# A change to a kernel

A Trainium2 kernel in raw Bass. Each change is traced through the code before it is run; then its result is given, and at the end why.

## The inputs

From the reference program:

~~~python
kernel_name = 'mk_decoder_postln_d1_seqx_r8_180b69'
~~~

The reference program's inputs, by name, type and shape:

~~~text
x: float32 [4, 256, 256]
ctx_2048: float32 [4, 256, 256]
L0_attn_W_K: float32 [16, 128, 256]
L0_attn_W_Q: float32 [16, 128, 256]
L0_attn_W_V: float32 [16, 128, 256]
L0_attn_W_O: float32 [256, 2048]
L0_xattn_q_w: float32 [256, 256]
L0_xattn_q_b: float32 [256]
L0_xattn_k_w: float32 [256, 256]
L0_xattn_k_b: float32 [256]
L0_xattn_v_w: float32 [256, 256]
L0_xattn_v_b: float32 [256]
L0_xattn_k_img_w: float32 [256, 256]
L0_xattn_k_img_b: float32 [256]
L0_xattn_v_img_w: float32 [256, 256]
L0_xattn_v_img_b: float32 [256]
L0_xattn_o_w: float32 [256, 256]
L0_xattn_o_b: float32 [256]
L0_xattn_norm_q_w: float32 [256]
L0_xattn_norm_k_w: float32 [256]
L0_xattn_norm_k_img_w: float32 [256]
L0_ffn_gate_w: float32 [256, 8]
L0_ffn_gate_b: float32 [8]
L0_ffn_w1: float32 [8, 256, 1024]
L0_ffn_b1: float32 [8, 1024]
L0_ffn_w2: float32 [8, 1024, 256]
L0_ffn_b2: float32 [8, 256]
~~~

## The kernel

This version passes the check below. Parts that the changes do not touch are left out, as marked.

~~~python
import concourse.bass as bass
from concourse import mybir
from contextlib import ExitStack
def build_decoder_layer(nc, xT_d, x_d, w_attn_d, ctxT_d, w_x_d, qb_d, kb_d, vb_d, ob_d, nq_d, nk_d,
                        gate_w_d, gate_b_d, w1_d, b1_d, w2_d, b2_d, xs_d, ys_d, out_d):
    f32 = mybir.dt.float32
    f32r = mybir.dt.float32r
    bf16 = mybir.dt.bfloat16
    u32 = mybir.dt.uint32
    i32 = mybir.dt.int32
    ALU = mybir.AluOpType
    ACT = mybir.ActivationFunctionType
    AX = mybir.AxisListType
    P = 128
    D = 256
    DC = D // P
    B = x_d.shape[1] // 2
    TT = x_d.shape[1]
    N = TT * P
    S = N // B
    PAIRS = w_attn_d.shape[0]
    H = 2 * PAIRS
    DH = P
    STEPS = H * B
    XH = 16
    XD = D // XH
    ITEMS = XH * B
    E = w1_d.shape[0]
    F = w1_d.shape[3]
    FC = F // P
    SCALE = float(DH) ** -0.5
    XSCALE = float(XD) ** -0.5
    MASKED = 1e10 * SCALE
    LN_EPS = 1e-5
    RMS_EPS = 1e-6
    PART = 512
    BIG = 3.0e38
    RSQRT_SEED = 1597463007.0
    AWAY = 4.0 * E * N
    CAP = N
    ctx = ExitStack()
    with ctx:
        def sem(name):
            return ctx.enter_context(nc.semaphore(name))
        def sb(stack, name, shape, dt=f32):
            return stack.enter_context(nc.sbuf_tensor(name, shape, dt))
# ... lines 47 to 49 left out
        mv = sb(ctx, "mv", [P, TT, 2])
        rstd = sb(ctx, "rstd", [P, TT])
        shift = sb(ctx, "shift", [P, TT])
        warm = sb(ctx, "warm", [P, 1])
        nt_a = sb(ctx, "nt_a", [P, TT])
        nt_b = sb(ctx, "nt_b", [P, TT])
        nt_c = sb(ctx, "nt_c", [P, TT])
        eps_ln = sb(ctx, "eps_ln", [P, 1])
        eps_rms = sb(ctx, "eps_rms", [P, 1])
        kss = sb(ctx, "kss", [P, TT])
        qss = sb(ctx, "qss", [P, TT])
        krs = sb(ctx, "krs", [P, TT])
        qrs = sb(ctx, "qrs", [P, TT])
        ctxT = sb(ctx, "ctxT", [P, DC, N])
        w_x = sb(ctx, "w_x", [P, 4, DC, D])
# ... lines 65 to 83 left out
        before = sb(ctx, "before", [P, P], bf16)
# ... lines 85 to 107 left out
        QT = [sb(s1, f"QT{i}", [P, N]) for i in range(2)]
        KT = [sb(s1, f"KT{i}", [P, N]) for i in range(2)]
        V = sb(s1, "V", [P, TT, 2 * DH])
        Sm = [sb(s1, f"Sm{i}", [P, 384]) for i in range(2)]
        Pr = [sb(s1, f"Pr{i}", [P, 384]) for i in range(2)]
        PT = [sb(s1, f"PT{i}", [P, 384]) for i in range(2)]
# ... lines 114 to 121 left out
        QA = [sb(s2, f"QA{i}", [P, XH // 2, S], f32r) for i in range(2)]
        QB = [sb(s2, f"QB{i}", [P, XH // 2, S], f32r) for i in range(2)]
# ... lines 124 to 131 left out
        XK = [XK0, XK1]
# ... lines 133 to 155 left out
        bank = [ctx.enter_context(nc.psum_tensor(f"bank{i}", [P, 512], f32)) for i in range(8)]
# ... lines 157 to 163 left out
        ps_xt = bank[6:8]
        names = """x_in0 x_in1 acc_in wqk_in0 wqk_in1 wv_in wo_in misc_in
            x0_written slots_zeroed
            zeroed ident_ready mask_ready x_split wqk_hi_ready wqk_split wv_hi_ready wv_split wo_hi_ready wo_split
            qk_done qk_evac v_done v_evac s_done s_masked exp_done rinv_ready p_norm pt_done pt_evac
            pv_done zhi_ready zlo_ready o_done o_added chain
            x1_ready xt_done xt_evac
            xk_done xv_done k_ready k_ss v_ready q_done q_ready q_ss
            pool_step krs_ready stats_ready rstd_ready weights_ready stack_ready stk_done stk_evac_act stk_evac_dve qzero_ready vzero_ready vd_ready
            xs_done xmax_ready xexp_done xrinv_ready xp_norm xpt_done xpt_evac xpv_done xz_evac
            xo_done xbias_ready xo_added
            x2_ready x2t_done x2t_evac g_in g_done sub_ready gexp_done sel_ready rank_done rank_read slots_ready cum_ready
            xs_written w_in0 w_in1 b2_in xg_in xgt_done xgt_ready h_done h_gelu h_hi_ready h_split w2_hi_ready w2_split y_done y_evac y_stored
            ylo_in yhi_in0 yhi_in1 yhi_in2 yhi_in3 yhi_in4 yhi_in5 yhi_in6 yhi_in7 var_ready root_ready factors_ready out_ready out_written""".split()
        s = {n: sem(n) for n in names}
        block = ctx.enter_context(nc.Block())
        def pairs_loop(eng, body):
            body(0, first_pair=True)
            with eng.Fori(1, PAIRS - 1) as p:
                body(p)
            body(PAIRS - 1, last_pair=True)
        ROUNDS = [(0, TT - 2), (TT - 2, TT)]
        H_PARTS = (0, 3, 6)
        NP = len(H_PARTS)
        STACK_AT = (6, 7, 8, 9, 11, 12, 13, 14)
# ... lines 189 to 200 left out
        def _(sp):
            half = N // 2
            sp.dma_start(xT_raw[:, :, 0:half], xT_d[:, :, 0:half]).then_inc(s["x_in0"], 16)
            sp.dma_start(w_raw[:, 0, :], w_attn_d[0, :, 0, :]).then_inc(s["wqk_in0"], 16)
            sp.dma_start(xT_raw[:, :, half:N], xT_d[:, :, half:N]).then_inc(s["x_in1"], 16)
            sp.dma_start(w_raw[:, 2, :], w_attn_d[0, :, 2, :]).then_inc(s["wv_in"], 16)
            sp.dma_start(w_raw[:, 1, :], w_attn_d[0, :, 1, :]).then_inc(s["wqk_in1"], 16)
# ... lines 208 to 214 left out
            sp.dma_start(w_raw[:, 1, :], w_attn_d[1, :, 1, :]).then_inc(s["wqk_in1"], 16)
            sp.dma_start(ctxT[:, :, :], ctxT_d).then_inc(s["misc_in"], 16)
            sp.dma_start(w_x[:, :, :, :], w_x_d).then_inc(s["misc_in"], 16)
            sp.dma_start(vb_col[:, :], vb_d).then_inc(s["misc_in"], 16)
            for n, row in enumerate((qb_d, kb_d, ob_d, nq_d, nk_d)):
                sp.dma_start(rows_bc[:, n, :], row.partition_broadcast(P)).then_inc(s["misc_in"], 16)
            sp.dma_start(gate_w[:, :, :], gate_w_d).then_inc(s["g_in"], 16)
            sp.dma_start(gate_b[:, :], gate_b_d.partition_broadcast(P)).then_inc(s["g_in"], 16)
# ... lines 223 to 270 left out
        def _(pool):
# ... lines 272 to 300 left out
            def split(part, hi, lo, hi_sem, hi_count, done):
                pool.nop(nofuse=True)
                g.tensor_copy(hi[:, :], w_raw[:, part, :]).then_inc(hi_sem, 1)
                pool.wait_ge(hi_sem, hi_count)
                g.tensor_tensor(lo[:, :], w_raw[:, part, :], hi[:, :].bitcast(f32), ALU.subtract).then_inc(done, 1)
            def split_wo(p, first_pair=False):
                pool.wait_ge(s["wo_in"], 16 * p + 16)
                if not first_pair:
                    pool.wait_ge(s["o_done"], TT * p)
                split(3, wo_hi, wo_lo, s["wo_hi_ready"], p + 1, s["wo_split"])
# ... lines 311 to 334 left out
            def stepped(ins):
                pool_steps[0] += 1
                ins.then_inc(s["pool_step"], 1)
                pool.wait_ge(s["pool_step"], pool_steps[0])
            def stack_make(u):
                b, k, j = u // 4, u // 2 % 2, u % 2
                t = 2 * b + j
                src, r = (k_tok, krs) if k == 0 else (q_tok, qrs)
                pool.wait_ge(s["krs_ready"], 1)
                if u >= 1:
                    pool.wait_ge(s["stack_ready"], u)
                stepped(g.tensor_scalar(kn[:, :], src[:, t, :], r[:, t:t + 1], None, ALU.mult))
                stepped(g.tensor_tensor(kn[:, :], kn[:, :], rows_bc[:, 4 - k, :], ALU.mult))
                if u >= 2:
                    pool.wait_ge(s["stk_done"], 2 * u - 2)
                hi, lo, whole = stack_parts(u, kn)
                stepped(g.tensor_copy(hi, whole))
                g.tensor_tensor(lo, whole, hi.bitcast(f32), ALU.subtract).then_inc(s["stack_ready"], 1)
            def rsqrt(dst, src, scale, eps, a, z):
                x, xh, y, t = nt_a[:, a:z], nt_c[:, a:z], dst[:, a:z], nt_b[:, a:z]
                stepped(g.tensor_scalar(x, src, scale, eps, ALU.mult, ALU.add))
                stepped(g.tensor_scalar(xh, x, -0.5, None, ALU.mult))
                stepped(g.tensor_scalar(y.bitcast(i32), x.bitcast(i32), -0.5, RSQRT_SEED, ALU.mult, ALU.add))
                for _ in range(3):
                    stepped(g.tensor_tensor(t, y, y, ALU.mult))
                    stepped(g.tensor_tensor(t, t, xh, ALU.mult))
                    stepped(g.tensor_scalar(t, t, 1.5, None, ALU.add))
                    stepped(g.tensor_tensor(y, y, t, ALU.mult))
            def q_scale(a, z):
                pool.wait_ge(s["q_ss"], z)
                rsqrt(qrs, qss[:, a:z], 1.0 / D, RMS_EPS, a, z)
                stepped(g.tensor_scalar(qrs[:, a:z], qrs[:, a:z], XSCALE, None, ALU.mult))
            stack_make(0)
            stack_make(1)
            pool.wait_ge(s["o_added"], STEPS)
            for i in range(2):
                g.memset(Vd[i][:, :, :, :], 0.0).then_inc(s["vzero_ready"], 1)
            pool.wait_ge(s["vzero_ready"], 2)
            def v_blocks(b):
                if b >= 2:
                    pool.wait_ge(s["xpv_done"], XH * (b - 1))
                pool.wait_ge(s["v_ready"], 2 * b + 2)
                for kc in range(2):
                    for u in range(2):
                        blocks = Vd[b % 2][:, kc, 8 * u:8 * u + 8, :].rearrange("p h n -> p (h n)")
                        diag = bass.AP(blocks.tensor, blocks.offset, [blocks.ap[0], [P + XD, 8], [1, XD]])
                        src = v_tok[:, 2 * b + kc, u * P:(u + 1) * P].rearrange("p (h d) -> p h d", h=8)
                        g.tensor_copy(diag, src).then_inc(s["vd_ready"], 1)
# ... lines 383 to 399 left out
            pool.wait_ge(s["stats_ready"], 1)
            rsqrt(rstd, mv[:, 0:TT - 2, 1], 1.0, LN_EPS, 0, TT - 2)
            pool.sem_inc(s["rstd_ready"], 1)
            pool.wait_ge(s["slots_zeroed"], 16 * (2 * E - 1))
# ... lines 404 to 431 left out
        def o_bank(p, t):
            return ps_v if isinstance(p, int) and p == PAIRS - 1 and t >= 3 and t % 2 == 1 else ps_o
        def stack_reads(n):
            batch, m = n // 8, n % 8
            return (6 * batch + (m // 2 + 1 if m < 4 else m - 1), 6 * batch + ((m + 1) // 2 if m < 4 else m - 1))
        @block.tensor
        def _(pe):
            mm = nc.tensor.matmul
            def three(out, lh, ll, rh, rl, start, stop):
                mm(out, lh, rh, start=start, stop=False)
                mm(out, lh, rl, start=False, stop=False)
                return mm(out, ll, rh, start=False, stop=stop)
# ... lines 444 to 475 left out
            def transposes(i, buf, fill=False):
                pe.wait_ge(s["p_norm"], i + 1)
                if not fill:
                    pe.wait_ge(s["pt_evac"], i)
                for k in range(3):
                    last = nc.tensor.transpose(ps_t[:, k * P:(k + 1) * P], Pr[buf][:, k * P:(k + 1) * P], ident[:, :])
                last.then_inc(s["pt_done"], 1)
            def pv(p, st, fill=False):
                hh, b = st // B, st % B
                i = 8 * p + st
                pe.wait_ge(s["v_evac"], TT * p + 2 * b + 2)
                pe.wait_ge(s["pt_evac"], i + 1)
                if not fill:
                    pe.wait_ge(s["zlo_ready"], i)
                mm(ps_z[:, 0:S], V[:, 2 * b, hh * DH:(hh + 1) * DH], PT[st % 2][:, 0:S], start=True, stop=False)
                mm(ps_z[:, P:S], V[:, 2 * b + 1, hh * DH:(hh + 1) * DH], PT[st % 2][:, S:S + P],
                   start=False, stop=True).then_inc(s["pv_done"], 1)
            def o_unit(p, t, fill=False):
                if t == 0:
                    pe.wait_ge(s["wo_split"], p + 1)
                pe.wait_ge(s["zlo_ready"], 8 * p + 5 + t // 2)
                ps = o_bank(p, t)
                if isinstance(p, int) and p == PAIRS - 1 and t >= 3:
                    pe.wait_ge(s["k_ready"], TT)
                    pe.wait_ge(s["o_added"], TT * p + t - 1)
                elif not fill:
                    pe.wait_ge(s["o_added"], TT * p + t)
                for hh in range(2):
                    last = three(ps[:, 0:D], z_hi[:, hh, t * P:(t + 1) * P], z_lo[:, hh, t * P:(t + 1) * P],
                                 wo_hi[:, hh * D:(hh + 1) * D], wo_lo[:, hh * D:(hh + 1) * D], hh == 0, hh == 1)
                last.then_inc(s["o_done"], 1)
            def xk_unit(t):
                pe.wait_ge(s["misc_in"], 16 * 8)
                pe.wait_ge(s["v_evac"], TT * PAIRS)
                if t >= 1:
                    pe.wait_ge(s["k_ready"], t)
                for c in range(DC):
                    last = mm(ps_v[:, 0:D], ctxT[:, c, t * P:(t + 1) * P], w_x[:, 1, c, :],
                              start=c == 0, stop=c == DC - 1)
                last.then_inc(s["xk_done"], 1)
            def xv_unit(t):
                pe.wait_ge(s["qk_evac"], 4 * H)
                if t >= 2:
                    pe.wait_ge(s["v_ready"], t - 1)
                for c in range(DC):
                    last = mm(ps_qk[t % 2][:, 0:D], ctxT[:, c, t * P:(t + 1) * P], w_x[:, 2, c, :],
                              start=c == 0, stop=c == DC - 1)
                last.then_inc(s["xv_done"], 1)
# ... lines 524 to 549 left out
                        v_unit(*v_tiles[1])
                    if last_pair and 2 <= st < 6:
                        xk_unit(2 * (st - 2) + 1)
                    if o_tiles:
                        o_unit(*o_tiles[1])
                    if started:
                        pv(prev_p, prev, fill=first_pair and st == 1)
            pe.wait_ge(s["x_split"], 2)
            for u in range(2):
                qk_unit(0, 0, u, fill=True)
            pe.wait_ge(s["x_split"], 4)
            for u in range(2, 4):
                qk_unit(0, 0, u)
            for t in range(4):
                v_unit(0, t, fill=True)
            pe.wait_ge(s["ident_ready"], 7)
            pairs_loop(pe, attend)
            transposes(STEPS - 1, 1)
            def stack_half(n):
                u, q = n // 2, n % 2
                pe.wait_ge(s["stack_ready"], u + 1)
                if n < 2:
                    pe.wait_ge(s["v_ready"], TT)
                else:
                    pe.wait_ge(s["stk_evac_act"], stack_reads(n - 2)[0])
                    if n > 2:
                        pe.wait_ge(s["stk_evac_dve"], stack_reads(n - 2)[1])
                for hp in range(4 * q, 4 * q + 4):
                    last = nc.tensor.transpose(ps_stack[q][:, (hp % 4) * P:(hp % 4 + 1) * P],
                                               stack[u % 2][:, 2 * hp:2 * hp + 2, :]
                                               .rearrange("p a n -> p (a n)").bitcast(f32), ident[:, :])
                last.then_inc(s["stk_done"], 1)
            def xt_unit(t):
                pe.wait_ge(s["x1_ready"], t + 1)
                if t >= 2:
                    pe.wait_ge(s["xt_evac"], t - 1)
                for c in range(DC):
                    last = nc.tensor.transpose(ps_s[t % 2][:, c * P:(c + 1) * P], acc[:, t, c * P:(c + 1) * P],
                                               ident[:, :])
                last.then_inc(s["xt_done"], 1)
            def q_unit(t):
                pe.wait_ge(s["xt_evac"], t + 1)
                ps = bank[4 + t % 2] if t < 4 else bank[5]
                if t == 2 or t == 3:
                    pe.wait_ge(s["q_ready"], t - 1)
                elif t >= 4:
                    pe.wait_ge(s["q_ready"], t)
                for c in range(DC):
                    last = mm(ps[:, 0:D], xT1[:, c, t * P:(t + 1) * P], w_x[:, 0, c, :],
                              start=c == 0, stop=c == DC - 1)
                last.then_inc(s["q_done"], 1)
            def x_scores(j):
                b, h = j // XH, j % XH
                if h == 0:
                    pe.wait_ge(s["stk_evac_act"], stack_reads(8 * b + 7)[0])
                    pe.wait_ge(s["stk_evac_dve"], stack_reads(8 * b + 7)[1])
                if j >= 2:
                    pe.wait_ge(s["xexp_done"], j - 1)
                q_ = (QA, QB)[h % 2][b % 2]
                for qt in range(2):
                    last = mm(ps_s[j % 2][:, qt * S:(qt + 1) * S], q_[:, h // 2, qt * P:(qt + 1) * P],
                              XK[b % 2][:, h // 2, :], start=True, stop=True)
                last.then_inc(s["xs_done"], 1)
            def x_transposes(j):
                pe.wait_ge(s["xp_norm"], j + 1)
                if j >= 2:
                    pe.wait_ge(s["xpt_evac"], j - 1)
                for kc in range(2):
                    for qt in range(2):
                        last = nc.tensor.transpose(ps_xt[j % 2][:, kc * S + qt * P:kc * S + (qt + 1) * P],
                                                   xP[j % 3][:, qt, kc * P:(kc + 1) * P], ident[:, :])
                last.then_inc(s["xpt_done"], 1)
            def x_pv(j):
                b, h = j // XH, j % XH
                g = j // 8
                if h == 0:
                    pe.wait_ge(s["vd_ready"], 4 * b + 4)
                pe.wait_ge(s["xpt_evac"], j + 1)
                if h % 8 == 0:
                    if g < 2:
                        pe.wait_ge(s["q_ready"], 4 if g == 0 else TT)
                    else:
                        pe.wait_ge(s["xz_evac"], g - 1)
                for kc in range(2):
                    last = mm(bank[4 + g % 2][:, 0:S], Vd[b % 2][:, kc, h, :], xPT[j % 2][:, kc, :],
                              start=h % 8 == 0 and kc == 0, stop=h % 8 == 7 and kc == 1)
                last.then_inc(s["xpv_done"], 1)
            def xo_unit(t):
                b = t // 2
                pe.wait_ge(s["xz_evac"], 2 * b + 2)
                pe.wait_ge(s["stk_evac_act"], stack_reads(8 * min(b + 1, B - 1) + 7)[0])
                pe.wait_ge(s["stk_evac_dve"], stack_reads(8 * min(b + 1, B - 1) + 7)[1])
                if b == B - 1:
                    pe.wait_ge(s["rank_read"], 1)
                for c in range(DC):
                    last = mm(ps_stack[t % 2][:, 0:D], xz[b % 2][:, c, (t % 2) * P:(t % 2 + 1) * P], w_x[:, 3, c, :],
                              start=c == 0, stop=c == DC - 1)
                last.then_inc(s["xo_done"], 1)
            def x2t_unit(v):
                pe.wait_ge(s["x2_ready"], 2 * v + 2)
                if v >= 2:
                    pe.wait_ge(s["x2t_evac"], v - 1)
                for t in (2 * v, 2 * v + 1):
                    for c in range(DC):
                        at = (t % 2 * DC + c) * P
                        last = nc.tensor.transpose(ps_stack[v % 2][:, at:at + P], acc[:, t, c * P:(c + 1) * P], ident[:, :])
                last.then_inc(s["x2t_done"], 1)
            def gate_unit(r):
                t0, t1 = ROUNDS[r]
                pe.wait_ge(s["x2t_evac"], t1 // 2)
                pe.wait_ge(s["g_in"], 16 * 3)
                for t in range(t0, t1):
                    for c in range(DC):
                        last = mm(ps_stack[0][:, t * E:(t + 1) * E], xT1[:, c, t * P:(t + 1) * P], gate_w[:, c, :],
                                  start=c == 0, stop=c == DC - 1)
                last.then_inc(s["g_done"], 1)
            def rank_unit(r):
                t0, t1 = ROUNDS[r]
                end = t1 + 1 if r else t1
                pe.wait_ge(s["sel_ready"], r + 1)
                out = ps_stack[1]
                out = out[:, 0:(TT + 1) * E].rearrange("p (t e) -> p t e", e=E)
                mm(out[:, t0:end, :], before[:, :], sel[:, t0:end, :],
                   start=True, stop=False)
                for t in range(end - 1):
                    a = max(t + 1, t0)
                    last = mm(out[:, a:end, :], ones_bf[:, :], sel[:, t:t + 1, :].to_broadcast([P, end - a, E]),
                              start=False, stop=t == end - 2)
                last.then_inc(s["rank_done"], 1)
            o_unit(PAIRS - 1, 2)
            pv(PAIRS - 1, 7)
            for t in range(3, TT):
                o_unit(PAIRS - 1, t)
            for n in range(4):
                stack_half(n)
            for t in range(TT):
                xt_unit(t)
                if 1 <= t < 5:
                    q_unit(t - 1)
            for n in range(4, 8):
                stack_half(n)
            for j in range(ITEMS):
                b, h = j // XH, j % XH
                x_scores(j)
                if j >= 2:
                    x_transposes(j - 2)
                if b == 0 and h in (0, 2, 4, 6):
                    q_unit(4 + h // 2)
                if b >= 1 and h == 4:
                    xo_unit(2 * b - 2)
                    xo_unit(2 * b - 1)
                if b + 1 < B and h in STACK_AT:
                    if h == STACK_AT[0] and b >= 1:
                        pe.wait_ge(s["xo_added"], 2 * b)
                    stack_half(8 * (b + 1) + STACK_AT.index(h))
                if b == B - 1:
                    if h == 9:
                        x2t_unit(0)
                    if h == 10:
                        x2t_unit(1)
                        x2t_unit(2)
                    if h == 12:
                        gate_unit(0)
                if j >= 3:
                    x_pv(j - 3)
            x_transposes(ITEMS - 2)
            x_pv(ITEMS - 3)
            x_transposes(ITEMS - 1)
            rank_unit(0)
            x_pv(ITEMS - 2)
            x_pv(ITEMS - 1)
            xo_unit(TT - 2)
            xo_unit(TT - 1)
            x2t_unit(TT // 2 - 1)
            gate_unit(1)
            rank_unit(1)
            pe.wait_ge(s["cum_ready"], 1)
            def xg_transposes(count_in):
                pe.wait_ge(s["xg_in"], count_in)
                for c in range(DC):
                    last = nc.tensor.transpose(bank[4][:, c * P:(c + 1) * P], xg[:, c * P:(c + 1) * P], ident[:, :])
                last.then_inc(s["xgt_done"], 1)
            xg_transposes(16)
            lo = 0
            for e in range(E):
                w1e = w1[e % 2]
                hi = pe.value_load(cum_i[0:1, e:e + 1], min_val=1, max_val=3 * E)
                pe.wait_ge(s[f"w_in{e % 2}"], 32 * (e // 2 + 1))
                with pe.Fori(lo, hi) as i:
                    pe.wait_ge(s["xgt_ready"], i + 1)
                    for f in range(FC):
                        pe.wait_ge(s["h_gelu"], i * FC + f + FC - 3)
                        for c in range(DC):
                            last = mm(bank[f % 4][:, 0:P], w1e[:, c, f * P:(f + 1) * P], xgT[:, c, :],
                                      start=c == 0, stop=c == DC - 1)
                        last.then_inc(s["h_done"], 1)
                    xg_transposes(i * 16 + 32)
# ... lines 747 to 756 left out
        def _(act):
            A = nc.scalar.activation
            def qk_evac(p, hh, u):
                act.wait_ge(s["qk_done"], 8 * p + 4 * hh + u + 1)
                dst = (QT if u % 2 == 0 else KT)[hh][:, u // 2 * 512:u // 2 * 512 + 512]
                A(dst, ps_qk[u % 2][:, :], ACT.Copy, scale=1.0 if u % 2 == 0 else -SCALE).then_inc(s["qk_evac"], 1)
            def v_evac(p, t):
                act.wait_ge(s["v_done"], TT * p + t + 1)
                A(V[:, t, :], ps_v[:, 0:D], ACT.Copy).then_inc(s["v_evac"], 1)
            def z_high(p, st):
                hh, b = st // B, st % B
                act.wait_ge(s["pv_done"], 8 * p + st + 1)
                A(z_hi[:, hh, b * S:(b + 1) * S], ps_z[:, 0:S], ACT.Copy).then_inc(s["zhi_ready"], 1)
            def exps(p, st, first_pair):
                buf = st % 2
                act.wait_ge(s["s_masked"], 8 * p + st + 1)
                if not (first_pair and st < 2):
                    act.wait_ge(s["pt_done"], 8 * p + st - 1)
                A(Pr[buf][:, 0:P], Sm[buf][:, 0:P], ACT.Exp, bias=nmax[buf][:, 0:1], scale=-1.0,
                  accum_out=rsum[buf][:, 0:1])
                A(Pr[buf][:, P:384], Sm[buf][:, P:384], ACT.Exp, bias=nmax[buf][:, 1:2], scale=-1.0,
                  accum_out=rsum[buf][:, 1:2]).then_inc(s["exp_done"], 1)
            def k_squares(t):
                act.wait_ge(s["k_ready"], t + 1)
                if t >= 1:
                    act.wait_ge(s["k_ss"], t)
                A(junk[:, :], k_tok[:, t, :], ACT.Square, accum_out=kss[:, t:t + 1]).then_inc(s["k_ss"], 1)
            def xv_evac(t):
                act.wait_ge(s["xv_done"], t + 1)
                A(v_tok[:, t, :], ps_qk[t % 2][:, 0:D], ACT.Copy).then_inc(s["v_ready"], 1)
# ... lines 787 to 812 left out
            z_high(PAIRS - 1, 6)
            def stack_read(n):
                b, k, j, q = n // 8, n // 4 % 2, n // 2 % 2, n % 2
                cols = slice(j * P, (j + 1) * P)
                if k == 0 and q == 1:
                    return
                act.wait_ge(s["stk_done"], n + 1)
                if n == 4:
                    act.wait_ge(s["qzero_ready"], 4)
                dst, rows = (XK, slice(0, P)) if k == 0 else (QA, slice(0, P // 2))
                A(dst[b % 2][rows, 4 * q:4 * q + 4, cols], ps_stack[q][rows, :].rearrange("p (a n) -> p a n", a=4),
                  ACT.Copy).then_inc(s["stk_evac_act"], 1)
            def q_squares(t):
                act.wait_ge(s["q_ready"], t + 1)
                if t >= 1:
                    act.wait_ge(s["q_ss"], t)
                else:
                    act.wait_ge(s["k_ss"], TT)
                A(junk[:, :], q_tok[:, t, :], ACT.Square, accum_out=qss[:, t:t + 1]).then_inc(s["q_ss"], 1)
            def xt_evac(t):
                act.wait_ge(s["xt_done"], t + 1)
                A(xT1[:, :, t * P:(t + 1) * P], ps_s[t % 2][:, 0:D].rearrange("p (c n) -> p c n", c=DC),
                  ACT.Copy).then_inc(s["xt_evac"], 1)
            def x_exps(j):
                act.wait_ge(s["xmax_ready"], j + 1)
                if j >= 3:
                    act.wait_ge(s["xpt_done"], j - 2)
                for qt in range(2):
                    last = A(xP[j % 3][:, qt, :], ps_s[j % 2][:, qt * S:(qt + 1) * S], ACT.Exp,
                             bias=xnmax[j % 3][:, qt:qt + 1], accum_out=xrsum[j % 3][:, qt:qt + 1])
                last.then_inc(s["xexp_done"], 1)
            def xpt_evac(j):
                act.wait_ge(s["xpt_done"], j + 1)
                if j >= 2:
                    act.wait_ge(s["xpv_done"], j - 1)
                A(xPT[j % 2][:, :, :], ps_xt[j % 2][:, :].rearrange("p (a n) -> p a n", a=2), ACT.Copy)\
                    .then_inc(s["xpt_evac"], 1)
            def xz_evac(g):
                b = g // 2
                act.wait_ge(s["xpv_done"], 8 * (g + 1))
                if b >= 2:
                    act.wait_ge(s["xo_done"], 2 * (b - 1))
                A(xz[b % 2][:, g % 2, :], bank[4 + g % 2][:, 0:S], ACT.Identity, bias=vb_col[:, g % 2:g % 2 + 1])\
                    .then_inc(s["xz_evac"], 1)
            def x2t_evac(v):
                act.wait_ge(s["x2t_done"], v + 1)
                A(xT1[:, :, 2 * v * P:(2 * v + 2) * P].rearrange("p c (t n) -> p t c n", t=2),
                  ps_stack[v % 2][:, :].rearrange("p (t c n) -> p t c n", t=2, c=DC), ACT.Copy).then_inc(s["x2t_evac"], 1)
            def gate_exp():
                act.wait_ge(s["sub_ready"], 1)
                A(probs[:, :, :], logits[:, :, :], ACT.Exp).then_inc(s["gexp_done"], 1)
            def norm_root(count, a, z):
                act.wait_ge(s["var_ready"], count)
                A(rstd[:, a:z], mv[:, a:z, 1], ACT.Sqrt, bias=eps_ln[:, 0:1]).then_inc(s["root_ready"], 1)
            z_high(PAIRS - 1, 7)
            act.wait_ge(s["k_ss"], TT)
            A(krs[:, :], kss[:, :], ACT.Sqrt, scale=1.0 / D, bias=eps_rms[:, 0:1]).then_inc(s["root_ready"], 1)
            stack_read(0)
            norm_root(1, 0, TT // 2)
            stack_read(2)
            norm_root(2, TT // 2, TT)
            act.wait_ge(s["misc_in"], 16 * 8)
            for t in range(TT):
                xt_evac(t)
                if t == 2:
                    q_squares(0)
                    q_squares(1)
                    act.wait_ge(s["q_ss"], 2)
                    A(qrs[:, 0:2], qss[:, 0:2], ACT.Sqrt, scale=1.0 / D, bias=eps_rms[:, 0:1])\
                        .then_inc(s["root_ready"], 1)
                    A(warm[:, :], eps_rms[:, :], ACT.Exp)
            for n in range(4, 8):
                stack_read(n)
            for j in range(ITEMS):
                b, h = j // XH, j % XH
                if j >= 2:
                    xpt_evac(j - 2)
                x_exps(j)
                if b == 0 and h in (1, 3, 5, 7):
                    if h == 1:
                        q_squares(2)
                        q_squares(3)
                    q_squares(4 + h // 2)
                if b + 1 < B and h - 1 in STACK_AT:
                    stack_read(8 * (b + 1) + STACK_AT.index(h - 1))
                if b == B - 1:
                    if h in (10, 11):
                        x2t_evac(h - 10)
                    if h == 11:
                        x2t_evac(2)
                if j >= 10 and (j - 3) % 8 == 7:
                    xz_evac((j - 10) // 8)
            xpt_evac(ITEMS - 2)
            xpt_evac(ITEMS - 1)
            xz_evac(2 * B - 1)
            norm_root(3, TT - 2, TT)
            x2t_evac(TT // 2 - 1)
            gate_exp()
            act.wait_ge(s["cum_ready"], 1)
            act.wait_ge(s["g_in"], 16 * 3)
            def w2_high(e):
                act.wait_ge(s[f"w_in{e % 2}"], 32 * (e // 2 + 1))
                for f in range(0, FC, 2):
                    last = A(w2_hi[e % 2][:, f:f + 2, :], w2[e % 2][:, f:f + 2, :], ACT.Copy)
                last.then_inc(s["w2_hi_ready"], 1)
            w2_high(0)
            lo = 0
            for e in range(E):
                hi = act.value_load(cum_i[0:1, e:e + 1], min_val=1, max_val=3 * E)
                if 1 <= e < E - 1:
                    act.wait_ge(s["y_done"], lo + 1)
                    d = s[f"w_in{(e + 1) % 2}"]
                    act.dma_start(w1[(e + 1) % 2][:, :, :], w1_d[e + 1]).then_inc(d, 16)
                    act.dma_start(w2[(e + 1) % 2][:, :, :], w2_d[e + 1]).then_inc(d, 16)
                with act.Fori(lo, hi) as i:
                    for f in range(FC):
                        act.wait_ge(s["h_done"], i * FC + f + 1)
                        if f in H_PARTS:
                            act.wait_ge(s["h_split"], i * NP + 1 + H_PARTS.index(f))
                        A(hT[:, f, :], bank[f % 4][:, 0:P], ACT.Gelu_apprx_tanh, bias=b1[:, e, f:f + 1])\
                            .then_inc(s["h_gelu"], 1)
                if e + 1 < E:
                    w2_high(e + 1)
                lo = hi
            for g in range(TT // 2):
                norm_root(4 + g, 2 * g, 2 * g + 2)
                act.wait_ge(s["factors_ready"], g + 1)
                for t in (2 * g, 2 * g + 1):
                    A(acc[:, t, :], acc[:, t, :], ACT.Identity, scale=rstd[:, t:t + 1], bias=shift[:, t:t + 1])\
                        .then_inc(s["out_ready"], 1)
        @block.vector
        def _(dve):
            v = nc.vector
            chain_count = [0]
            def chained(ins):
                chain_count[0] += 1
                ins.then_inc(s["chain"], 1)
                dve.wait_ge(s["chain"], chain_count[0])
            def inverse(dst, count):
                dve.wait_ge(s["root_ready"], count)
                return v.reciprocal(dst, dst)
            def split_x(half):
                cols = slice(half * 512, (half + 1) * 512)
                dve.wait_ge(s[f"x_in{half}"], 16)
                for c in range(DC):
                    chained(v.tensor_copy(xT_hi[:, c, cols], xT_raw[:, c, cols]))
                    v.tensor_tensor(xT_lo[:, c, cols], xT_raw[:, c, cols], xT_hi[:, c, cols].bitcast(f32),
                                    ALU.subtract).then_inc(s["x_split"], 1)
            def split_w(part, hi, lo, done):
                chained(v.tensor_copy(hi[:, :], w_raw[:, part, :]))
                v.tensor_tensor(lo[:, :], w_raw[:, part, :], hi[:, :].bitcast(f32), ALU.subtract).then_inc(done, 1)
            def mask_max(p, st, first_pair):
                buf = st % 2
                dve.wait_ge(s["s_done"], 8 * p + st + 1)
                if not (first_pair and st < 2):
                    dve.wait_ge(s["exp_done"], 8 * p + st - 1)
                dve.nop(nofuse=True)
                for a, z in ((0, P), (P, 384)):
                    last = v.tensor_tensor_reduce(out=Sm[buf][:, a:z], in0=ps_s[buf][:, a:z], in1=mask[:, a:z],
                                                  scale=1.0, scalar=BIG, op0=ALU.add, op1=ALU.min,
                                                  accum_out=nmax[buf][:, (a > 0):(a > 0) + 1])
                last.then_inc(s["s_masked"], 1)
            def pt_evac(i, buf, fill=False):
                dve.wait_ge(s["pt_done"], i + 1)
                if not fill:
                    dve.wait_ge(s["pv_done"], i - 1)
                v.tensor_copy(PT[buf][:, :], ps_t[:, 0:384]).then_inc(s["pt_evac"], 1)
            def o_add(p, t, start=False):
                m = TT * p + t
                dve.wait_ge(s["o_done"], m + 1)
                if not start:
                    dve.wait_ge(s["o_added"], m)
                v.tensor_tensor(acc[:, t, :], acc[:, t, :], o_bank(p, t)[:, 0:D], ALU.add).then_inc(s["o_added"], 1)
            def z_low(p, st):
                hh, b = st // B, st % B
                dve.wait_ge(s["zhi_ready"], 8 * p + st + 1)
                cols = slice(b * S, (b + 1) * S)
                v.tensor_tensor(z_lo[:, hh, cols], ps_z[:, 0:S], z_hi[:, hh, cols].bitcast(f32), ALU.subtract)\
                    .then_inc(s["zlo_ready"], 1)
            def normalise(i, buf):
                dve.wait_ge(s["exp_done"], i + 1)
                v.reciprocal(rinv[buf][:, :], rsum[buf][:, :]).then_inc(s["rinv_ready"], 1)
                dve.wait_ge(s["rinv_ready"], i + 1)
                v.tensor_scalar(Pr[buf][:, 0:P], Pr[buf][:, 0:P], rinv[buf][:, 0:1], None, ALU.mult)
                v.tensor_scalar(Pr[buf][:, P:384], Pr[buf][:, P:384], rinv[buf][:, 1:2], None, ALU.mult)\
                    .then_inc(s["p_norm"], 1)
            def k_add(t):
                dve.wait_ge(s["xk_done"], t + 1)
                if t == 0:
                    dve.wait_ge(s["misc_in"], 16 * 8)
                v.tensor_tensor(k_tok[:, t, :], ps_v[:, 0:D], rows_bc[:, 1, :], ALU.add).then_inc(s["k_ready"], 1)
            def soften(p, first_pair=False, last_pair=False):
# ... lines 1005 to 1023 left out
            v.memset(eps_ln[:, :], LN_EPS)
            v.memset(eps_rms[:, :], RMS_EPS)
            split_x(0)
            dve.wait_ge(s["wqk_in0"], 16)
# ... lines 1028 to 1036 left out
            def stack_make(u):
                t = u % 2
                dve.wait_ge(s["stack_ready"], u)
                chained(v.scalar_tensor_tensor(out=qn[:, :], in0=q_tok[:, t, :], scalar=qrs[:, t:t + 1],
                                               in1=rows_bc[:, 3, :], op0=ALU.mult, op1=ALU.mult))
                dve.wait_ge(s["stk_done"], 2 * u - 2)
                hi, lo, whole = stack_parts(u, qn)
                chained(v.tensor_copy(hi, whole))
                v.tensor_tensor(lo, whole, hi.bitcast(f32), ALU.subtract).then_inc(s["stack_ready"], 1)
            def stack_read(n):
                b, k, j, q = n // 8, n // 4 % 2, n // 2 % 2, n % 2
                cols = slice(j * P, (j + 1) * P)
                if k == 0 and q == 0:
                    return
                dve.wait_ge(s["stk_done"], n + 1)
                if n == 4:
                    dve.wait_ge(s["qzero_ready"], 4)
                dst, rows = (XK, slice(0, P)) if k == 0 else (QB, slice(P // 2, P))
                v.tensor_copy(dst[b % 2][rows, 4 * q:4 * q + 4, cols],
                              ps_stack[q][rows, :].rearrange("p (a n) -> p a n", a=4)).then_inc(s["stk_evac_dve"], 1)
            def row_stats(t):
                chained(v.bn_stats(stats[:, t, :], acc[:, t, :]))
                return v.bn_aggr(mv[:, t, :], stats[:, t, :])
            def norm_apply(t, ready):
                v.tensor_scalar(acc[:, t, :], acc[:, t, :], mv[:, t, 0:1], rstd[:, t:t + 1],
                                ALU.subtract, ALU.mult).then_inc(ready, 1)
            def q_add(t):
                dve.wait_ge(s["q_done"], t + 1)
                ps = bank[4 + t % 2] if t < 4 else bank[5]
                v.tensor_tensor(q_tok[:, t, :], ps[:, 0:D], rows_bc[:, 0, :], ALU.add).then_inc(s["q_ready"], 1)
            def x_max(j):
                dve.wait_ge(s["xs_done"], j + 1)
                v.tensor_reduce(xnmax[j % 3][:, :], ps_s[j % 2][:, :].rearrange("p (a n) -> p a n", a=2), AX.X,
                                ALU.max, negate=True).then_inc(s["xmax_ready"], 1)
            def x_normalise(j):
                dve.wait_ge(s["xexp_done"], j + 1)
                v.reciprocal(xrinv[j % 3][:, :], xrsum[j % 3][:, :]).then_inc(s["xrinv_ready"], 1)
                dve.wait_ge(s["xrinv_ready"], j + 1)
                for qt in range(2):
                    last = v.tensor_scalar(xP[j % 3][:, qt, :], xP[j % 3][:, qt, :], xrinv[j % 3][:, qt:qt + 1], None,
                                           ALU.mult)
                last.then_inc(s["xp_norm"], 1)
            def xo_add(t, stats_sem="chain"):
                dve.wait_ge(s["xo_done"], t + 1)
                dve.wait_ge(s["xbias_ready"], TT)
                v.tensor_tensor(acc[:, t, :], acc[:, t, :], ps_stack[t % 2][:, 0:D], ALU.add).then_inc(s["xo_added"], 1)
                dve.wait_ge(s["xo_added"], t + 1)
                if stats_sem == "chain":
                    chained(row_stats(t))
                else:
                    row_stats(t).then_inc(s[stats_sem], 1)
            def over_experts(a, t0, t1):
                return a.unsqueeze(2).to_broadcast([P, t1 - t0, E])
            def gate_logits(r):
                t0, t1 = ROUNDS[r]
                n = t1 - t0
                dve.wait_ge(s["g_done"], r + 1)
                chained(v.tensor_tensor(logits[:, t0:t1, :], ps_stack[0][:, t0 * E:t1 * E].rearrange("p (t e) -> p t e", t=n),
                                        gate_b[:, :].unsqueeze(1).to_broadcast([P, n, E]), ALU.add))
                for t in range(t0, t1):
                    last = v.max(top[:, t, :], logits[:, t, :])
                chained(last)
            def gate_index(r):
                t0, t1 = ROUNDS[r]
                for t in range(t0, t1):
                    last = v.max_index(top_i[:, t, :], top[:, t, :], logits[:, t, :])
                chained(last)
            def gate_select(r):
                t0, t1 = ROUNDS[r]
                n = t1 - t0
                chained(v.tensor_copy(top_f[:, t0:t1, :], top_i[:, t0:t1, 0:2]))
                for k, oneh in enumerate((first, second)):
                    last = v.tensor_tensor(oneh[:, t0:t1, :], iota_e[:, :].unsqueeze(1).to_broadcast([P, n, E]),
                                           over_experts(top_f[:, t0:t1, k], t0, t1), ALU.is_equal)
                chained(last)
                v.tensor_tensor(sel[:, t0:t1, :], first[:, t0:t1, :], second[:, t0:t1, :], ALU.add)\
                    .then_inc(s["sel_ready"], 1)
            def over_all(a):
                return a.unsqueeze(2).to_broadcast([P, TT, E])
            def gate_shift():
                v.tensor_tensor(logits[:, :, :], logits[:, :, :], over_all(top[:, :, 0]), ALU.subtract)\
                    .then_inc(s["sub_ready"], 1)
            def gate_weights():
                dve.wait_ge(s["gexp_done"], 1)
                chained(v.tensor_reduce(w12[:, :], probs[:, :, :], AX.X, ALU.add))
                chained(v.reciprocal(w12[:, :], w12[:, :]))
                chained(v.tensor_tensor(probs[:, :, :], probs[:, :, :], over_all(w12[:, :]), ALU.mult))
                chained(v.tensor_tensor(comb[:, :, :], probs[:, :, :], sel[:, 0:TT, :], ALU.mult))
                chained(v.tensor_reduce(w12[:, :], comb[:, :, :], AX.X, ALU.add))
                chained(v.reciprocal(w12[:, :], w12[:, :]))
                chained(v.tensor_tensor(comb[:, :, :], comb[:, :, :], over_all(w12[:, :]), ALU.mult))
            def slots(r):
                t0, t1 = ROUNDS[r]
                n = t1 - t0
                sl, st, st_hi = slot[:, t0:t1, :], slot_t[:, t0:t1, :], slot_u[:, t0:t1, :]
                dve.wait_ge(s["rank_done"], r + 1)
                last = v.tensor_tensor(sl, ps_stack[1][:, t0 * E:t1 * E].rearrange("p (t e) -> p t e", t=n),
                                       iota_slot[:, :].unsqueeze(1).to_broadcast([P, n, E]), ALU.add)
                if r == 0:
                    last.then_inc(s["rank_read"], 1)
                    dve.wait_ge(s["rank_read"], 1)
                else:
                    chained(last)
                v.scalar_tensor_tensor(out=st, in0=sel[:, t0:t1, :], scalar=-AWAY, in1=sl, op0=ALU.mult, op1=ALU.add)
                chained(v.scalar_tensor_tensor(out=st_hi, in0=sel[:, t0:t1, :], scalar=AWAY, in1=sl, op0=ALU.mult,
                                               op1=ALU.add))
                v.tensor_reduce(slot_lh[:, t0:t1, 0], st, AX.X, ALU.min)
                chained(v.tensor_reduce(slot_lh[:, t0:t1, 1], st_hi, AX.X, ALU.max))
                v.tensor_scalar(slot_lh[:, t0:t1, 0], slot_lh[:, t0:t1, 0], AWAY, None, ALU.add)
                chained(v.tensor_scalar(slot_lh[:, t0:t1, 1], slot_lh[:, t0:t1, 1], -AWAY, None, ALU.add))
                v.tensor_copy(slot_i[:, t0:t1, :], slot_lh[:, t0:t1, :]).then_inc(s["slots_ready"], 1)
            def count_tiles():
                chained(v.tensor_scalar(tiles_i[:, :], ps_stack[1][:, TT * E:(TT + 1) * E], P / 2 - 0.5, 1.0 / P,
                                        ALU.add, ALU.mult))
                chained(v.tensor_scalar(tiles_f[:, :], tiles_i[:, :], 1.0, None, ALU.max))
                chained(v.tensor_tensor_scan(cum_f[:, :], tiles_f[:, :], zeros_e[:, :], 0.0, ALU.add, ALU.add))
                v.tensor_copy(cum_i[:, :], cum_f[:, :]).then_inc(s["cum_ready"], 1)
            def slot_weights():
                for k in range(2):
                    chained(v.tensor_tensor(slot_t[:, :, :], slot[:, :, :], over_all(slot_lh[:, :, k]), ALU.is_equal))
                    chained(v.tensor_tensor(slot_t[:, :, :], slot_t[:, :, :], comb[:, :, :], ALU.mult))
                    chained(v.tensor_reduce(w_lh[:, :, k], slot_t[:, :, :], AX.X, ALU.add))
            def norm_half(g):
                half = range(g * TT // 2, (g + 1) * TT // 2)
                for t in half:
                    last = v.bn_stats(stats[:, t, :], acc[:, t, :])
                chained(last)
                for t in half:
                    last = v.bn_aggr(mv[:, t, :], stats[:, t, :])
                last.then_inc(s["var_ready"], 1)
                chained(inverse(rstd[:, half.start:half.stop], 2 + g))
                for t in half:
                    norm_apply(t, s["x1_ready"])
            o_add(PAIRS - 1, 1)
            pt_evac(STEPS - 1, 1)
            z_low(PAIRS - 1, 6)
            o_add(PAIRS - 1, 2)
            z_low(PAIRS - 1, 7)
            for t in range(3, TT):
                o_add(PAIRS - 1, t)
                if t == 3:
                    inverse(krs[:, :], 1).then_inc(s["krs_ready"], 1)
            stack_read(1)
            dve.wait_ge(s["o_added"], STEPS)
            norm_half(0)
            stack_read(3)
            norm_half(1)
            q_add(0)
            q_add(1)
            chained(inverse(qrs[:, 0:2], 4))
            chained(v.tensor_scalar(qrs[:, 0:2], qrs[:, 0:2], XSCALE, None, ALU.mult))
            stack_make(2)
            stack_make(3)
            q_add(2)
            q_add(3)
            for n in range(4, 8):
                stack_read(n)
            for j in range(ITEMS):
                b, h = j // XH, j % XH
                x_max(j)
                if j >= 1:
                    x_normalise(j - 1)
                if b == 0 and h in (1, 3, 5, 7):
                    q_add(4 + h // 2)
                if b + 1 < B and h - 1 in STACK_AT:
                    stack_read(8 * (b + 1) + STACK_AT.index(h - 1))
                if b >= 1 and h == 5:
                    xo_add(2 * b - 2)
                    xo_add(2 * b - 1)
                if b == B - 1:
                    if h == 6:
                        dve.sem_inc(s["stats_ready"], 1)
                    if h in (8, 9):
                        dve.wait_ge(s["rstd_ready"], 1)
                        for t in range(3 * (h - 8), 3 * (h - 7)):
                            norm_apply(t, s["x2_ready"])
                    if h == 13:
                        gate_logits(0)
                    if h == 14:
                        gate_index(0)
                    if h == 15:
                        gate_select(0)
            x_normalise(ITEMS - 1)
            slots(0)
            xo_add(TT - 2)
            xo_add(TT - 1, stats_sem="var_ready")
            chained(inverse(rstd[:, TT - 2:TT], 5))
            norm_apply(TT - 2, s["x2_ready"])
            norm_apply(TT - 1, s["x2_ready"])
            gate_logits(1)
            gate_index(1)
            gate_select(1)
            slots(1)
            count_tiles()
            gate_shift()
            def xgt_evac(count_done):
                dve.wait_ge(s["xgt_done"], count_done)
                v.tensor_copy(xgT[:, :, :], bank[4][:, 0:D].rearrange("p (c n) -> p c n", c=DC))\
                    .then_inc(s["xgt_ready"], 1)
            def w2_low(e):
                dve.wait_ge(s["w2_hi_ready"], e + 1)
                for f in range(0, FC, 2):
                    last = v.tensor_tensor(w2_lo[:, f:f + 2, :], w2[e % 2][:, f:f + 2, :],
                                           w2_hi[e % 2][:, f:f + 2, :].bitcast(f32), ALU.subtract)
                last.then_inc(s["w2_split"], 1)
            gate_weights()
            slot_weights()
            dve.wait_ge(s["b2_in"], 16)
# ... lines 1245 to 1269 left out
            def factors(g):
                two = slice(2 * g, 2 * g + 2)
                chained(inverse(rstd[:, two], 6 + g))
                v.scalar_tensor_tensor(out=shift[:, two], in0=mv[:, two, 0], scalar=-1.0, in1=rstd[:, two],
                                       op0=ALU.mult, op1=ALU.mult).then_inc(s["factors_ready"], 1)
            for g in range(TT // 2):
# ... lines 1276 to 1290 left out
def kernel(**inputs):
# ... lines 1292 to 1295 left out
    P = 128
    def chunks(a):
        n = a.shape[-2] // P
        b = a.reshape(*a.shape[:-2], n, P, a.shape[-1])
        return np.moveaxis(b, -3, -2)
# ... lines 1301 to 1303 left out
    def per_head(w):
        t = chunks(np.swapaxes(w, 1, 2))
        t = t.reshape(pairs, 2, *t.shape[1:])
        return np.moveaxis(t, 1, 2).reshape(pairs, P, 2, -1)
# ... lines 1308 to 1327 left out
    for name, a in laid.items():
        a = np.ascontiguousarray(a)
        arrays["in_" + name] = a
        args.append(nc.dram_tensor("in_" + name, a.shape, mybir.dt.from_np(a.dtype), kind="ExternalInput").ap())
    tiles = x.shape[0] // P
    slots = g["L0_ffn_w1"].shape[0] * x.shape[0]
    args.append(nc.dram_tensor("x_slots", (slots, x.shape[1]), mybir.dt.float32, kind="Internal").ap())
    args.append(nc.dram_tensor("y_slots", (slots, x.shape[1]), mybir.dt.float32, kind="Internal").ap())
    out = nc.dram_tensor("out", (P, tiles, x.shape[1]), mybir.dt.float32, kind="ExternalOutput").ap()
# ... lines 1337 to 1341 left out
~~~

## The check

Each version is built for the chip and then run in the instruction-level simulator with its race detector on. The run must end, and the outputs must be finite and agree with the reference within bounds. A version can fail by a data race, a semaphore race, a deadlock, NaN or inf, wrong values, a read of memory that it has not written, or a refusal by the build. The simulator fills memory that was never written with NaN and refuses most reads of bytes that still belong to an earlier tile.

## Change 1, to the kernel above

~~~diff
--- before.py
+++ after.py
@@ -603,6 +603,8 @@
                 if h == 0:
                     pe.wait_ge(s["stk_evac_act"], stack_reads(8 * b + 7)[0])
                     pe.wait_ge(s["stk_evac_dve"], stack_reads(8 * b + 7)[1])
+                if j == 0:
+                    pe.wait_ge(s["xt_evac"], TT)
                 if j >= 2:
                     pe.wait_ge(s["xexp_done"], j - 1)
                 q_ = (QA, QB)[h % 2][b % 2]
@@ -680,14 +682,20 @@
             pv(PAIRS - 1, 7)
             for t in range(3, TT):
                 o_unit(PAIRS - 1, t)
-            for n in range(4):
+            for t in range(2):
+                xt_unit(t)
+            q_unit(0)
+            xt_unit(2)
+            q_unit(1)
+            xt_unit(3)
+            stack_half(0)
+            stack_half(1)
+            q_unit(2)
+            q_unit(3)
+            for n in range(2, 8):
                 stack_half(n)
-            for t in range(TT):
+            for t in range(4, TT):
                 xt_unit(t)
-                if 1 <= t < 5:
-                    q_unit(t - 1)
-            for n in range(4, 8):
-                stack_half(n)
             for j in range(ITEMS):
                 b, h = j // XH, j % XH
                 x_scores(j)
@@ -867,22 +875,22 @@
             z_high(PAIRS - 1, 7)
             act.wait_ge(s["k_ss"], TT)
             A(krs[:, :], kss[:, :], ACT.Sqrt, scale=1.0 / D, bias=eps_rms[:, 0:1]).then_inc(s["root_ready"], 1)
+            norm_root(1, 0, TT // 2)
+            act.wait_ge(s["misc_in"], 16 * 8)
+            for t in range(4):
+                xt_evac(t)
             stack_read(0)
-            norm_root(1, 0, TT // 2)
+            q_squares(0)
+            q_squares(1)
             stack_read(2)
+            act.wait_ge(s["q_ss"], 2)
+            A(qrs[:, 0:2], qss[:, 0:2], ACT.Sqrt, scale=1.0 / D, bias=eps_rms[:, 0:1]).then_inc(s["root_ready"], 1)
             norm_root(2, TT // 2, TT)
-            act.wait_ge(s["misc_in"], 16 * 8)
-            for t in range(TT):
-                xt_evac(t)
-                if t == 2:
-                    q_squares(0)
-                    q_squares(1)
-                    act.wait_ge(s["q_ss"], 2)
-                    A(qrs[:, 0:2], qss[:, 0:2], ACT.Sqrt, scale=1.0 / D, bias=eps_rms[:, 0:1])\
-                        .then_inc(s["root_ready"], 1)
-                    A(warm[:, :], eps_rms[:, :], ACT.Exp)
+            A(warm[:, :], eps_rms[:, :], ACT.Exp)
             for n in range(4, 8):
                 stack_read(n)
+            for t in range(4, TT):
+                xt_evac(t)
             for j in range(ITEMS):
                 b, h = j // XH, j % XH
                 if j >= 2:
@@ -1156,7 +1164,7 @@
                     chained(v.tensor_tensor(slot_t[:, :, :], slot[:, :, :], over_all(slot_lh[:, :, k]), ALU.is_equal))
                     chained(v.tensor_tensor(slot_t[:, :, :], slot_t[:, :, :], comb[:, :, :], ALU.mult))
                     chained(v.tensor_reduce(w_lh[:, :, k], slot_t[:, :, :], AX.X, ALU.add))
-            def norm_half(g):
+            def norm_stats(g):
                 half = range(g * TT // 2, (g + 1) * TT // 2)
                 for t in half:
                     last = v.bn_stats(stats[:, t, :], acc[:, t, :])
@@ -1164,7 +1172,9 @@
                 for t in half:
                     last = v.bn_aggr(mv[:, t, :], stats[:, t, :])
                 last.then_inc(s["var_ready"], 1)
-                chained(inverse(rstd[:, half.start:half.stop], 2 + g))
+            def norm_half(g, count):
+                half = range(g * TT // 2, (g + 1) * TT // 2)
+                chained(inverse(rstd[:, half.start:half.stop], count))
                 for t in half:
                     norm_apply(t, s["x1_ready"])
             o_add(PAIRS - 1, 1)
@@ -1176,15 +1186,17 @@
                 o_add(PAIRS - 1, t)
                 if t == 3:
                     inverse(krs[:, :], 1).then_inc(s["krs_ready"], 1)
+            dve.wait_ge(s["o_added"], STEPS)
+            norm_stats(0)
+            norm_half(0, 2)
             stack_read(1)
-            dve.wait_ge(s["o_added"], STEPS)
-            norm_half(0)
-            stack_read(3)
-            norm_half(1)
             q_add(0)
             q_add(1)
-            chained(inverse(qrs[:, 0:2], 4))
+            norm_stats(1)
+            chained(inverse(qrs[:, 0:2], 3))
             chained(v.tensor_scalar(qrs[:, 0:2], qrs[:, 0:2], XSCALE, None, ALU.mult))
+            norm_half(1, 4)
+            stack_read(3)
             stack_make(2)
             stack_make(3)
             q_add(2)
~~~

### Trace

1. Hunks in order.
- PE `x_scores`: adds `xt_evac >= TT` at j == 0, guarding `ps_s`.
- PE tail: `xt_unit(0..3)`, `q_unit(0..3)` and `stack_half(0..7)` reordered, with `xt_unit(4..7)` last. Touches `ps_s`, banks 4/5, `ps_stack`, `xt_done`, `q_done`, `stk_done`.
- ACT tail: `norm_root(1)` and `xt_evac(0..3)` first; `stack_read`, `q_squares`, the `qrs` root and `norm_root(2)` reordered; `xt_evac(4..7)` after `stack_read(7)`. Touches `root_ready`, `xT1`, `rstd`, `qrs`, `junk`.
- DVE: `norm_half` split into `norm_stats(g)` and `norm_half(g, count)`.
- DVE tail: `stack_read(1)`, `q_add(0,1)`, `norm_stats(1)`, the `qrs` inverse, `norm_half(1, 4)`, `stack_read(3)` reordered.

2. Constants. `i = 8 * p + st` and `o_added` of `TT * p + t` fit B = 4, TT = 8, S = 256. STEPS = 2·PAIRS·4 = 8·PAIRS, the total count of `o_added`. Half 0 is tiles 0..3, half 1 is tiles 4..7.

3. `root_ready` counts. The ACT increments now come in the order: `krs` (1), `norm_root(1, 0, 4)` (2), `qrs[:, 0:2]` (3), `norm_root(2, 4, 8)` (4). The DVE waits are `inverse(krs, 1)`, `norm_half(0, 2)`, `inverse(qrs[:, 0:2], 3)`, `norm_half(1, 4)`. The swap of 3 and 4 is made on both sides. Later waits are 5 and `6 + g`, matching `norm_root(3)` as the fifth increment. All increments are on ACT, in its strict FIFO, so no other producer can satisfy a count.

4. Does each norm have its statistics? `norm_stats(0)` increments `var_ready` to 1 after `o_added >= STEPS`; `norm_root(1)` waits 1. `norm_stats(1)` gives 2 and `norm_root(2)` waits 2. `norm_half(1, 4)` then waits `root_ready >= 4`, which implies `var_ready` 2, so its reads of `mv[:, 4:8]` follow their aggregation. The `rstd` halves are disjoint. Bias `eps_ln` is memset by DVE long before; the moved `misc_in` wait still precedes the reads of `vb_col` in `xz_evac`, and `norm_root` does not use that DMA's data.

5. Deadlock walk, first part. DVE: `norm_stats(0)`. ACT: roots to 2. DVE: `x1_ready` to 4. PE: `xt_unit(0)` and `xt_unit(1)` run; `q_unit(0)` waits `xt_evac >= 1`, supplied by ACT's `xt_evac(0)`. `xt_unit(2)` waits `xt_evac >= 1`, `q_unit(1)` waits 2, `xt_unit(3)` waits 2 and `x1_ready` 4. None needs tile 4, so half 0 is enough. ACT's `xt_evac(3)` then gets `xt_done` 4.

6. Second part. `stack_half(0)` and `stack_half(1)` need `stack_ready >= 1` (Pool's `stack_make(0)`, behind `krs_ready`) and `v_ready >= 8`, from work already done on ACT. DVE's `stack_read(1)` needs `stk_done >= 2`; PE has nothing between that depends on DVE beyond `x1_ready` 4, so it clears. ACT's `stack_read(0)` makes `stk_evac_act` 1. DVE `q_add(0)`, `q_add(1)` make `q_ready` 2; that frees `q_unit(2)` (waits 1) and `q_unit(3)` (waits 2, `xt_evac` 4), and also ACT's `q_squares(0)` and `q_squares(1)`.

7. Third part. ACT's `stack_read(2)` needs `stk_done >= 3`. `stack_half(2)` has u = 1: `stack_ready >= 2` from Pool, and `stack_reads(0) = (1, 0)`, so `stk_evac_act >= 1`, satisfied. `stack_half(3)`: `stack_reads(1) = (1, 1)`, satisfied by `stack_read(1)`. ACT then gives root 3; DVE, blocked at the `qrs` inverse, goes on. Is `norm_root(2)` blocked by DVE waiting for root 3? No: `norm_stats(1)` stands before that inverse. Root 4 follows, `x1_ready` reaches 8, and `stack_read(3)` finds `stk_done` 4.

8. Fourth part. DVE `stack_make(2)`: `stack_ready >= 2`, `stk_done >= 2`; `stack_make(3)`: 3 and 4. `stack_half(4)` needs `stack_ready` 3 and `(2, 1)`; `stack_half(5)` needs `(2, 2)`, met by `stack_read(2)` on ACT and `stack_read(3)` on DVE. `stack_half(6)` needs `(3, 3)`, `stack_half(7)` needs `(4, 4)`: `stack_read(4)` and `stack_read(5)` on both engines. On DVE these come after `q_add(2)` and `q_add(3)`, whose units PE issued before `stack_half(2)`. No cycle.

9. `stack_read(4)` also waits `qzero_ready >= 4`. Now `xt_unit(4)` stands behind `stack_half(6)`, which waits on that read. Could the producer of `qzero_ready` wait for `xt_done` above 4? Its lines are left out. No printed line makes a cycle, so this stays a residual risk.

10. Last part. `xt_unit(4)` waits `xt_evac >= 3` and `xt_unit(5)` waits 4, both satisfied; `xt_unit(6)` waits 5. ACT reaches `xt_evac(4)` after `stack_read(7)`, whose `stk_done` 8 is already available from PE. `x_scores(0)` waits `xt_evac >= 8`, reachable since ACT does `xt_evac(7)` before `x_exps(0)`.

11. Does anything overwrite `ps_s` under a reader? Formerly ACT's order put all `xt_evac` before `stack_read(4..7)`, so the `stk_evac_act >= 6` wait covered them. That cover is gone, and the added `xt_evac >= TT` at j == 0 replaces it for both `ps_s[0]` and `ps_s[1]`. For the first use, `xt_unit(0)` waits `x1_ready`, which follows every earlier DVE read of scores. Closed.

12. Banks 4 and 5: does the earlier `q_unit(0)` hit stage-one data there? It follows `xt_evac >= 1`, which derives from `x1_ready`, issued after DVE saw `o_added >= STEPS`. The last `o_add`, `z_low`, `pt_evac` and `k_add` precede it, and `z_high` precedes `z_low` through `zhi_ready`. `q_unit(2)` on bank 4 waits `q_ready` 1, `q_unit(3)` on bank 5 waits 2, `q_unit(4)` on bank 5 waits 4. The Trainium skill calls for guarding PSUM by bank between engines; each read completes through a semaphore before the next write there.

13. SBUF overlays. `xT1` and `q_tok` writes now start sooner, yet both still descend from `o_added >= STEPS`, past the last `o_unit` reading `z_hi`, `wo_hi` and so on. `junk` keeps its chain: `k_ss >= TT`, then `q_ss >= t`. The `qrs` root waits `q_ss >= 2`; the DVE scale is chained after its inverse, and `stack_make(2)` reads after that. On Vector the skill says program order does not make a read-after-write safe; `chained` and the `root_ready` waits supply it here.

14. `acc`. `norm_apply(4..7)` finishes before `xt_unit(4..7)` through `x1_ready` 5..8. The bias add behind `xbias_ready` is in left-out lines; `xt_done` still counts tiles 0..7 in order, so a wait of t + 1 on it keeps its meaning. `xo_add` waits `xbias_ready >= TT` well later.

15. Weighing. All counts agree, the waits form no cycle in printed code, and values are the same operations in another order. The riskiest new access is `x_scores(0)`/`x_scores(1)` overwriting `ps_s` while ACT evacuates tiles 6 and 7; `pe.wait_ge(s["xt_evac"], TT)` closes it. What remains is the unseen producer of `qzero_ready`. The forecast is that the version passes.

Verdict before the run: it passes the check (chance of passing: 89 in 100).

### Result

The version passed the check.

## Why change 1 passed

A near version failed with a data race:

~~~text
PsumBankConflict: PSUM bank conflict (core 0): Activation READ(bank2) and the earlier PE WRITE(bank2) both use PSUM bank 2, partitions 0-31, and nothing orders them: the earlier instruction is PE instruction #1690 and engine Activation is only synchronized with PE instructions through #1686.
Prior Instruction I-2258 :  PE Matmult out=[dt.float32@bank2_set+256:[[512, 128], [1, 256]]] in=[dt.float32r@XK0_set:[[2048, 128], [1, 256]], dt.float32r@QA0_set+128:[[2048, 128], [1, 128]]] start_tensor_calc=True stop_tensor_calc=True tile_size=(128, 128) tile_position=(0, 0)  update:S[xs_done]++1
[cut]
~~~

From that version to this one:

~~~diff
--- before.py
+++ after.py
@@ -604,4 +604,6 @@
                     pe.wait_ge(s["stk_evac_act"], stack_reads(8 * b + 7)[0])
                     pe.wait_ge(s["stk_evac_dve"], stack_reads(8 * b + 7)[1])
+                if j == 0:
+                    pe.wait_ge(s["xt_evac"], TT)
                 if j >= 2:
                     pe.wait_ge(s["xexp_done"], j - 1)
~~~

The change moves `xt_evac(4)` to `xt_evac(7)` on ACT behind `stack_read(4)` to `stack_read(7)`. Before it, every `xt_evac` came ahead of those reads on ACT's queue. So the wait of `x_scores(0)` on `stk_evac_act` (6, from `stack_reads(7)`) also proved `ps_s` evacuated. After the move that count is reached before `xt_evac(4)`. The last remaining order is the wait of `xt_unit(7)`, `xt_evac` at least 6, which leaves tiles 6 and 7 uncovered.

The line that keeps it right is `pe.wait_ge(s["xt_evac"], TT)` at j == 0. The near version lacks only that. Its message names a PE write of bank 2 from `QA0` at +128 and `XK0` that updates `xs_done`: the second matmul of `x_scores(0)`. The ACT read is not named; likely it is `xt_evac(6)`, which reads `ps_s[0]` and waits only for `xt_done` 7. The same gap would leave `xt_evac(7)` against `x_scores(1)` (not run).

The rule comes from message and skill page together: TensorE and ScalarE accesses to one PSUM bank and quadrant need an order. The page adds that the chip raises an error instead of stalling.

The trace in hindsight. The forecast was right. Step 11 decided it: the cover by "`stk_evac_act >= 6`" was lost, and the new wait replaces it for both `ps_s` buffers; step 15 names the same pair, tiles 6 and 7. The recounts hold: `stack_reads` of 2, 3, 4 and 5 give (2, 1), (2, 2), (3, 3) and (4, 4), and `root_ready` runs 1 to 4 in the same order on ACT and DVE.

Step 9 rested on left-out lines for `qzero_ready`; the pass shows no deadlock there in the simulator. Step 12 (earlier users of banks 4 and 5) and step 14 (the bias add behind `xbias_ready`) also leaned on unprinted lines, and the race detector found nothing in either.

To carry over. When evacuations are moved later on an engine's queue, check each wait that covered them only because a later instruction on that queue raised its semaphore, and give the next writer of that PSUM bank a wait on the evacuation itself.
